# A change to a kernel

A Trainium2 kernel in raw Bass. Each change is traced through the code before it is run; then its result is given, and at the end why.

## The inputs

From the reference program:

~~~python
kernel_name = 'mk_xattn_ffn_d2_seqx_r2_39b8f1'
~~~

The reference program's inputs, by name, type and shape:

~~~text
x: float32 [4, 2048, 512]
ctx_1024: float32 [4, 128, 512]
mask_Bx1xSxS2_bf0: bool [4, 1, 2048, 128]
L0_xattn_Wq: float32 [512, 512]
L0_xattn_bq: float32 [512]
L0_xattn_Wk: float32 [512, 512]
L0_xattn_bk: float32 [512]
L0_xattn_Wv: float32 [512, 512]
L0_xattn_bv: float32 [512]
L0_xattn_Wo: float32 [512, 512]
L0_xattn_bo: float32 [512]
L0_xattn_temperature: float32 [16, 1, 1]
L0_ffn_w1: float32 [2048, 512]
L0_ffn_b1: float32 [2048]
L0_ffn_w2: float32 [512, 2048]
L0_ffn_b2: float32 [512]
L1_xattn_wq_w: float32 [512, 512]
L1_xattn_wq_b: float32 [512]
L1_xattn_wk_w: float32 [512, 512]
L1_xattn_wk_b: float32 [512]
L1_xattn_wv_w: float32 [512, 512]
L1_xattn_wv_b: float32 [512]
L1_xattn_wo_w: float32 [512, 512]
L1_xattn_wo_b: float32 [512]
L1_xattn_ln_g: float32 [512]
L1_xattn_ln_b: float32 [512]
L1_ffn_weight: float32 [512, 512]
L1_ffn_aux_weight1: float32 [512, 512]
L1_ffn_aux_weight2: float32 [512, 512]
L1_ffn_bias: float32 [512]
~~~

## The kernel

This version passes the check below. Parts that the changes do not touch are left out, as marked.

~~~python
import itertools
from contextlib import ExitStack
from typing import NamedTuple
import numpy as np
import concourse.bass as bass
from concourse import mybir
F32, F32R, BF16, U8 = mybir.dt.float32, mybir.dt.float32r, mybir.dt.bfloat16, mybir.dt.uint8
ALU = mybir.AluOpType
ACT = mybir.ActivationFunctionType
AX = mybir.AxisListType.X
RMAX = bass.bass_isa.ReduceOp.max
P = 128
NB, SEQ, D, KEYS = 4, 2048, 512, 128
# ... lines 14 to 16 left out
KC = D // P
FC = F // P
TPG = 4
GPB = SEQ // (TPG * P)
TPB = TPG * GPB
# ... lines 22 to 26 left out
MAGIC = 12582912.0
def f32(ap):
    return ap.bitcast(F32)
# ... lines 30 to 32 left out
    def wait_ge(self, e, i):
        if not isinstance(i, int) or i >= 0:
            e.wait_ge(self.sem, (i + 1) * self.unit)
def row(ap, i):
# ... lines 37 to 40 left out
def three(e, out, a, b, first, last):
    (ah, al), (bh, bl) = a, b
    e.matmul(out, ah, bh, start=first, stop=False)
    e.matmul(out, ah, bl, start=False, stop=False)
    return e.matmul(out, al, bh, start=False, stop=last)
def cut(i):
    return slice(i * P, i * P + P)
def prepare(nc, A, scr, ident, identb):
    with ExitStack() as ctx:
        def sb(name, shape, dt=F32):
            return ctx.enter_context(nc.sbuf_tensor("p_" + name, shape, dt))
        def ev(name, unit=1):
            return Event(scr["sem"]("p_" + name), unit)
        bank = [ctx.enter_context(nc.psum_tensor(f"p_bank{i}", [P, 512], F32)) for i in range(6)]
        bankb = [ctx.enter_context(nc.psum_tensor(f"p_bankb{i}", [P, 1024], BF16)) for i in range(2)]
        raw = [scr["xb"][1], sb("raw", [P, KC, D]), scr["xb"][0]]
        slot = [scr["wo"], scr["wq"], [sb(f"slot{h}", [P, KC, D], F32R) for h in "hl"]]
        ctxT = [sb(f"ctxT{h}", [P, KC, NB * KEYS], F32R) for h in "hl"]
        t1 = ctxT
        k1 = [sb(f"k1{h}", [P, NB, D], F32R) for h in "hl"]
        v1 = [sb(f"v1{h}", [P, NB, D], F32R) for h in "hl"]
        stage = [sb(f"stage{i}", [P, D]) for i in range(4)]
        outs = [[sb(f"outs{i}{h}", [P, D], F32R) for h in "hl"] for i in range(4)]
        bd = [[[sb(f"bd{i}{c}{h}", [P, P], F32R) for h in "hl"] for c in range(KC)] for i in range(2)]
        bdf = [sb(f"bdf{i}", [P, P]) for i in range(KC)]
# ... lines 66 to 80 stand in the diff
            return A["L0_ffn_w1"][i * D:(i + 1) * D, :].rearrange("(j p) n -> p j n", p=P)
        def w2_rows(i):
# ... lines 83 to 100 stand in the diff
        by_act = [sum(k == "m" for k in kinds[:p + 1]) - 1 for p in range(len(kinds))]
        by_dve = [sum(k != "m" for k in kinds[:p + 1]) - 1 for p in range(len(kinds))]
        e_first, e_raw = [[ev(f"first{i}{q}", 16) for q in range(KC)] for i in range(2)], [ev(f"raw{i}", 16) for i in range(ring)]
        e_small, e_rows = ev("small", 16), ev("rows", 16)
        e_zero, e_ident, e_identb, e_ones, e_half, e_diag, e_zeroed = (
# ... lines 106 to 118 stand in the diff
        e_centred, e_share, e_eye = ev("centred"), ev("share"), ev("eye")
        small = [(cols[:, 0, :], A["L0_xattn_bk"].rearrange("(c p) -> p c", p=P)),
# ... lines 121 to 127 stand in the diff
            def product(p, terms, n=D):
                if p >= 6:
                    if kinds[p - 6] == "m":
                        e_copied.wait_ge(e, by_act[p - 6])
                    else:
                        e_gone.wait_ge(e, by_dve[p - 6])
                for i, (a, b) in enumerate(terms):
                    last = three(e, bank[p % 6][:, 0:n], a, b, i == 0, i == len(terms) - 1)
                last.then_inc(*e_prod)
            def turn(q):
                which, i = divmod(q, 4)
                e_quant.wait_ge(e, q)
                e_identb.wait_ge(e, 0)
                for h in range(2):
                    e_turned.wait_ge(e, 2 * (q - 1) + h)
                    for m in (2 * h, 2 * h + 1):
                        for j in range(4):
                            part = qb[q % 3][:, m, cut(j)] if which else qb[q % 3][:, j, cut(m)]
# ... lines 146 to 153 stand in the diff
                e_stlo.wait_ge(e, 12 + b)
                for c in range(KC):
# ... lines 156 to 177 stand in the diff
                for c in range(KC):
                    e_bdl.wait_ge(e, KC * b + c)
# ... lines 180 to 211 stand in the diff
            def chunks():
                for q in range(KC):
                    for n, dst in ((0, ctxT), (1, slot[0])):
                        e_first[n][q].wait_ge(e, 0)
                        e.activation(dst[0][:, q, :], raw[n][:, q, :], ACT.Copy).then_inc(*e_chi)
            def weight(j, p_read):
                i = W_LOAD[j]
                if j == W_CENTRED:
                    e_centred.wait_ge(e, 0)
                else:
                    e_raw[i % ring].wait_ge(e, nth(i))
                e_prod.wait_ge(e, p_read)
                e.activation(slot[W_SLOT[j]][0][:], raw[i % ring][:], ACT.Copy).then_inc(*e_whi)
            def turned(q):
                which, i = divmod(q, 4)
                for h in range(2):
                    e_turn.wait_ge(e, 2 * q + h)
                    if which and h == 0:
                        e_wst[i % 2].wait_ge(e, i // 2 - 1)
                    ms = slice(2 * h, 2 * h + 2)
                    dst = wst[i % 2][:, ms, :] if which else scr["w1"][:, ms, i * D:(i + 1) * D]
                    e.activation(dst, bankb[h][:].rearrange("p (m n) -> p m n", m=2), ACT.Copy).then_inc(*e_turned)
            def staged(n, dst):
                e_gone.wait_ge(e, n)
                e.activation(dst, stage[n % 4][:], ACT.Copy).then_inc(*e_sthi)
            def halve(kind, n, dst):
                p = place[kind][n]
                e_prod.wait_ge(e, p)
                e.activation(dst, bank[p % 6][:], ACT.Copy).then_inc(*e_half_hi)
            def blocks(b):
                for c in range(KC):
                    e_gone.wait_ge(e, by_dve[place["bd"][KC * b + c]])
# ... lines 244 to 273 stand in the diff
                else:
                    e_prod.wait_ge(e, place["mb"][b - 1])
                for c in range(KC):
# ... lines 277 to 283 stand in the diff
                    p = place["m"][KC * b + i]
                    e_prod.wait_ge(e, p)
                    if n < 4:
                        e_stlo.wait_ge(e, 12 + n)
                    else:
                        e_mout[n % 4].wait_ge(e, n // 4 - 1)
# ... lines 290 to 306 stand in the diff
        @block.vector
        def _(e):
            steps = [0]
            def chunks():
                for q in range(KC):
                    for n, dst in ((0, ctxT), (1, slot[0])):
                        e_chi.wait_ge(e, 2 * q + n)
                        e.tensor_tensor(dst[1][:, q, :], raw[n][:, q, :], f32(dst[0][:, q, :]), ALU.subtract).then_inc(*e_clo)
            def weight(j):
                i, dst = W_LOAD[j], slot[W_SLOT[j]]
                e_whi.wait_ge(e, j)
                e.tensor_tensor(dst[1][:], raw[i % ring][:], f32(dst[0][:]), ALU.subtract).then_inc(*e_wlo)
# ... lines 319 to 332 stand in the diff
                steps[0] += 1
            def quantise(q):
                which, i = divmod(q, 4)
                r, scale = raw[Q_LOAD[q] % ring], scr["sw2" if which else "sw1"]
                n, lo = (1, i) if which else (4, 4 * i)
                src = r[:].rearrange("p j n -> p (j n)") if which else r[:]
                inv = am[:, 1, lo:lo + n]
                e_raw[Q_LOAD[q] % ring].wait_ge(e, nth(Q_LOAD[q]))
                after(e.tensor_reduce(am[:, 0, lo:lo + n], src, AX, ALU.max, apply_absolute_value=True))
# ... lines 342 to 355 stand in the diff
                e_sthi.wait_ge(e, n - 4)
                e_stlo.wait_ge(e, n - 4)
                fn(stage[n % 4][:], bank[p % 6][:]).then_inc(*e_gone)
            def biased(kind, bias, n, bs=range(NB)):
                e_rows.wait_ge(e, bias)
                for b in bs:
                    evacuated(kind, b, n + b, lambda o, i: e.tensor_tensor(o, i, rows[:, bias, :], ALU.add))
            def halve(kind, i, n, dst):
                p = place[kind][i]
                e_half_hi.wait_ge(e, n)
                e.tensor_tensor(dst[1], bank[p % 6][:], f32(dst[0]), ALU.subtract).then_inc(*e_gone)
            def blocks(b):
# ... lines 368 to 379 stand in the diff
            e_zeroed.wait_ge(e, 0)
            for j in range(4):
# ... lines 382 to 436 stand in the diff
            for i in range(TPG):
                last = e.bn_stats(st[:, i, :], x0[:, i, :])
            last.then_inc(*e_bn)
# ... lines 440 to 442 left out
            last.then_inc(*e_mv)
            e_mv.wait_ge(e, 0)
            e.tensor_scalar(rs[:, 0:TPG], mv[:, :, 1], LN_EPS, None, ALU.add).then_inc(*e_var)
# ... lines 446 to 454 stand in the diff
            weight(9)
        @block.gpsimd
        def _(e):
            e.memset(ident[:], 0.0).then_inc(*e_zero)
            e_zero.wait_ge(e, 0)
            e.affine_select(out=ident[:], in_=ident[:], compare_op=ALU.not_equal, fill=1.0, base=0, pattern=[[-1, P]],
                            channel_multiplier=1).then_inc(*e_ident)
            e_ident.wait_ge(e, 0)
            e.tensor_copy(identb[:], ident[:]).then_inc(*e_identb)
# ... lines 464 to 469 stand in the diff
            for n in range(8):
                if n >= 4:
                    e_send[n % 4].wait_ge(e, 1)
                low(n, [x[:] for x in outs[n % 4]])
            for b in range(NB):
                low(8 + b, [x[:, b, :] for x in k1])
            for b in range(NB):
                low(12 + b, [x[:, b, :] for x in v1])
            for b in range(NB):
                for i in range(KC):
                    n = (KC + 1) * b + i
                    e_copied.wait_ge(e, KC * b + i)
                    e.tensor_tensor(stage[n % 4][:, cut(i)], stage[n % 4][:, cut(i)], ident[:], ALU.add).then_inc(*e_eye)
# ... lines 483 to 486 left out
        def _(e):
            def load(i):
                r = i % ring
                free = i - ring
                if free in W_LOAD:
                    e_wlo.wait_ge(e, W_LOAD.index(free))
                elif free in Q_LOAD:
                    e_quant.wait_ge(e, Q_LOAD.index(free))
                elif free >= 0:
                    e_clo.wait_ge(e, 2 * (KC - 1) + free)
                e.dma_start(raw[r][:], order[i]).then_inc(*e_raw[r])
            def bias_row(i):
                e.dma_start(rows[:, i % 3, :], A[ROWS[i]].rearrange("(a n) -> a n", a=1).to_broadcast([P, D])).then_inc(*e_rows)
            def send_k(c):
                e_stlo.wait_ge(e, c)
                for h in range(2):
                    e.dma_start(scr["kt"][:, h, :, c, :].rearrange("b p n -> p b n"),
                                f32(outs[c][h][:]).rearrange("p (b n) -> p b n", b=NB)).then_inc(*e_send[c])
            def send_v(b):
                e_stlo.wait_ge(e, 4 + b)
                for h in range(2):
                    e.dma_start(scr["v"][b, h], f32(outs[b][h][:])).then_inc(*e_send[b])
            def send_m(b):
                for i in range(KC + 1):
# ... lines 511 to 513 left out
                    else:
                        e_gone.wait_ge(e, by_dve[place["mb"][b]])
                    e.dma_start(scr["m"][b, :, i, :], stage[n % 4][:]).then_inc(*e_mout[n % 4])
            def send_w2(i):
                u = i % 2
                e_turned.wait_ge(e, 2 * (4 + i) + 1)
                e.dma_start(scr["w2_dram"][:, :, cut(i)], wst[u][:].rearrange("p m (j n) -> p (m j) n", j=4)).then_inc(*e_wst[u])
            for q in range(KC):
# ... lines 522 to 554 stand in the diff
            for i in range(KC):
                e_gone.wait_ge(e, by_dve[place["wc"][i]])
                for h in range(2):
                    e.dma_start(scr["wc"][h, :, i, :], f32(outs[i][h][:])).then_inc(*e_send[i])
            for i in range(4):
                e_send[i].wait_ge(e, 5)
# ... lines 561 to 563 left out
            e_raw[20 % ring].wait_ge(e, nth(20))
            e_raw[21 % ring].wait_ge(e, nth(21))
def body_steps(e, fn, before, after, per=TPB):
    for kk in range(-before, per):
        fn(0, kk)
    with e.Fori(1, NB - 1) as b:
        for kk in range(per):
            fn(b, kk)
    for kk in range(per + after):
        fn(NB - 1, kk)
def there(b, off, per=TPB):
    return not isinstance(b, int) or 0 <= b * per + off < NB * per
def attend(nc, A, scr, ident):
    with ExitStack() as ctx:
        def sb(name, shape, dt=F32):
            return ctx.enter_context(nc.sbuf_tensor("a_" + name, shape, dt))
        def ev(name, unit=1):
            return Event(scr["sem"]("a_" + name), unit)
# ... lines 582 to 599 left out
        bq = sb("bq", [P, KC])
# ... lines 601 to 609 left out
        mvb = sb("mvb", [P, TPB, 2])
        mxb, rsb = sb("mxb", [P, TPB]), sb("rsb", [P, TPB])
        e_const, e_b = ev("const"), ev("bias", 16)
# ... lines 613 to 621 left out
        e_pv, e_vl, e_vs, e_chi, e_clo = ev("pv"), ev("vl"), ev("vs"), ev("chi"), ev("clo")
        e_o, e_xo, e_x1, e_bn1, e_st1 = ev("o"), ev("xbo"), ev("x1"), ev("bn1"), ev("stats1")
        e_mk = ev("mxkept")
        e_ve, e_half, e_v1, e_r1 = ev("var"), ev("half"), ev("var1"), ev("rstd1")
# ... lines 626 to 631 stand in the diff
            return idle_bank[kk + XT] if opening(b, kk) else x_bank
        def last_group(w):
            return isinstance(w, int) and w >= NT - 4
# ... lines 635 to 643 left out
        def _(e):
            def xt(b, kk):
                o = kk + XT
                if not there(b, o):
# ... lines 648 to 651 left out
                if there(b, kk + QUERY):
                    e_qlo.wait_ge(e, b * TPB + kk + QUERY)
                elif not opening(b, kk):
                    e_xlo.wait_ge(e, b * TPB + o - 1)
                bank = x_bank_of(b, kk)
# ... lines 657 to 741 left out
        def _(e):
# ... lines 743 to 751 left out
            def exp(b, kk, t):
# ... lines 753 to 755 left out
                for j in range(4):
                    last = e.activation(pr[:, t, j, :], s_bank[t][:, j * P:j * P + P], ACT.Exp,
                                        bias=nmax[kk % 2][:, t, j:j + 1], accum_out=sums[kk % 2][:, t, j:j + 1])
# ... lines 759 to 806 left out
        def _(e):
# ... lines 808 to 825 left out
            def plo(b, kk, slot):
# ... lines 827 to 830 left out
                at = slice(t * P, t * P + P)
                e.tensor_tensor(pT[1][:, :, at], pt_bank[t % 2][:].rearrange("p (j n) -> p j n", j=4),
                                           f32(pT[0][:, :, at]), ALU.subtract).then_inc(*e_plo)
            def qlo(b, kk):
                o = kk + QUERY
                if not there(b, o):
# ... lines 837 to 841 left out
                e.scalar_tensor_tensor(out=qT[o % 2][1][:], in0=x_bank[:], scalar=bq[:, c:c + 1],
                                                  in1=f32(qT[o % 2][0][:]), op0=ALU.add, op1=ALU.subtract).then_inc(*e_qlo)
            def vsum(b, kk):
                o = kk - VALUE
                if not there(b, o):
                    return
                u = b * TPB + o
                e_clo.wait_ge(e, u - 1)
                for i in range(2):
                    e_vl.wait_ge(e, 2 * u + i)
                    at = slice(64 * i, 64 * i + 64)
                    e.tensor_tensor(cs[at, :], v_bank[i][at, :], vl[at, :], ALU.add).then_inc(*e_vs)
            def x1(b, kk):
                o = kk - ADD
# ... lines 856 to 864 stand in the diff
                e.tensor_tensor_reduce(out=xr[o % 4][:], in0=out_bank(w)[:], in1=xr[o % 4][:], scale=1.0, scalar=-3.0e38,
                                       op0=ALU.add, op1=ALU.max, accum_out=mxb[:, o % TPB:o % TPB + 1]).then_inc(*e_x1)
            def x1_stats(b, kk):
                o = kk - ADD
                if not there(b, o):
# ... lines 870 to 874 left out
                e.memset(tick[:], 0.0)
                e.bn_aggr(mvb[:, o % TPB, :], st1[:]).then_inc(*e_st1)
# ... lines 877 to 888 stand in the diff
                    return
                g, G = o // 4, b * GPB + o // 4
# ... lines 891 to 901 left out
            def norm(b, kk):
                o = kk + NORM
                if o % 4 or not there(b, o):
# ... lines 905 to 913 left out
            def step(b, kk):
# ... lines 915 to 933 left out
                plo(b, kk, 2)
                smax(b, kk, 3)
# ... lines 936 to 942 stand in the diff
            e.memset(eps[:], LN_EPS).then_inc(*e_half)
            e_half.wait_ge(e, 0)
# ... lines 945 to 950 left out
            def prob(b, kk, t):
                if not there(b, kk):
# ... lines 953 to 955 left out
                e.tensor_tensor(p, p, rcp[kk % 2][:, t, :].unsqueeze(2).to_broadcast([P, 4, KEYS]), ALU.mult).then_inc(*e_pn)
            def xbo(b, kk):
                o = kk - WO
                if not there(b, o):
                    return
                e_xr[o % 4].wait_ge(e, b * (TPB // 4) + o // 4)
                e.tensor_tensor(xr[o % 4][:], xr[o % 4][:], bo[:], ALU.add).then_inc(*e_xo)
# ... lines 963 to 980 left out
            def rstd1(b, kk):
# ... lines 982 to 998 left out
        def _(e):
            def load(b, kk):
                o = kk + LOAD
                if o % 4 or not there(b, o):
                    return
                g, G = o // 4, b * GPB + o // 4
                if isinstance(G, int) and G < 2:
                    return
                e_xt.wait_ge(e, 4 * (G - 2) + 3)
                e.dma_start(xb[g % 2][:], row(x_g, G)).then_inc(*e_x[g % 2])
# ... lines 1009 to 1019 left out
            def vals(b, kk):
# ... lines 1021 to 1025 left out
                for h in range(2):
                    src = row(scr["v"], B)[h].rearrange("p (c j n) -> p c j n", c=KC, j=4)
                    for j in range(4):
                        at = 64 * (h ^ (j // 2)) + 32 * (j % 2)
# ... lines 1030 to 1055 left out
def rest(nc, A, scr, ident, identb, out):
    with ExitStack() as ctx:
        def sb(name, shape, dt=F32):
            return ctx.enter_context(nc.sbuf_tensor("f_" + name, shape, dt))
        def ev(name, unit=1):
            return Event(scr["sem"]("f_" + name), unit)
# ... lines 1062 to 1072 left out
        w1, w2, wc, rows, hm = (scr[n] for n in ("w1", "w2", "wch", "rows", "hmax"))
        hq = [w1[:].rearrange("p k (f n) -> p (k f) n", n=512),
              room[:, 0:8, :].bitcast(BF16).rearrange("p a (b n) -> p (a b) n", b=2)]
        xn2, xn3, V = ([room[:, i + j, :] for j in range(2)] for i in (8, 10, 12))
        square, row2 = room[:, 14, :], room[:, 15, :]
        RING, HR = 8, 4
# ... lines 1079 to 1083 left out
        ring = sb("ring", [P, RING, D])
        X = [ring[:, i, :] for i in range(RING)]
# ... lines 1086 to 1095 left out
        e_step, e_top, e_all, e_scale, e_bias = ev("step"), ev("top"), ev("all"), ev("scale"), ev("bias")
# ... lines 1097 to 1133 left out
        def _(e):
# ... lines 1135 to 1170 left out
            def turn(w, e_in, e_read, src, bank, e_done):
                if not 0 <= w < NT:
                    return
                e_in.wait_ge(e, w)
                e_read.wait_ge(e, w - 1)
                for k in range(KC):
                    last = e.transpose(bank[:, cut(k)], src[w % 2][:, cut(k)], ident[:])
                last.then_inc(*e_done)
# ... lines 1179 to 1219 left out
        def _(e):
            def relu(u):
# ... lines 1222 to 1225 left out
                for t in range(TPG):
                    at = slice(TPG * u + t, TPG * u + t + 1)
# ... lines 1228 to 1318 left out
        def _(e):
            steps = itertools.count()
            mean, rstd = scr["mean1"], scr["rstd1"]
            def after(ins):
                ins.then_inc(*e_step)
                e_step.wait_ge(e, next(steps))
            def quantise(u):
                if u >= NG:
                    return
                e_relu.wait_ge(e, u - 1)
                e_t.wait_ge(e, 2 * (u - 2) + 1)
                e.tensor_scalar(xn[u % 2][:], xb[u % 2][:], MAGIC, MAGIC, ALU.add, ALU.subtract).then_inc(*e_xn)
# ... lines 1331 to 1350 left out
            def rounded(n):
# ... lines 1352 to 1427 left out
            after(e.tensor_tensor(mx[:], scr["mx1"][:], mean[:], ALU.subtract))
# ... lines 1429 to 1436 left out
            e.scalar_tensor_tensor(out=scr["qb"][:], in0=mean[:], scalar=-1.0, in1=scr["qa"][:],
                                   op0=ALU.mult, op1=ALU.mult).then_inc(*e_scale)
# ... lines 1439 to 1501 left out
        def _(e):
# ... lines 1503 to 1531 left out
            def biased(w):
                if not 0 <= w < NT:
                    return
                e_xn2.wait_ge(e, w)
                e.tensor_tensor(X[w % RING], X[w % RING], rows[:, 1, :], ALU.add).then_inc(*e_xb)
# ... lines 1537 to 1552 left out
        def _(e):
# ... lines 1554 to 1561 left out
            def keep(u, s):
                if u == group(0) or 4 * (NG - 1 - u) + s in AT_HAND:
                    return
                e_mx.wait_ge(e, PAIRS * u + 2 * s + 1)
                e.dma_start(scr["hidden"][4 * u + s], hf[s][:]).then_inc(*e_keep[s])
# ... lines 1567 to 1582 left out
            def load(w):
                if not 0 <= w < NT:
                    return
                e_out[w % RING].wait_ge(e, w // RING - 1)
                if 4 <= w < 8:
                    e_hq.wait_ge(e, 1)
                e.dma_start(X[w % RING], scr["x1"][TPG * group(w // 4) + w % 4]).then_inc(*e_x[w % RING])
# ... lines 1590 to 1633 left out
def program(nc, A, out):
    def dram(name, shape, dt=F32):
        return nc.dram_tensor(name, shape, dt).ap()
    with ExitStack() as ctx:
        def sb(name, shape, dt=F32):
            return ctx.enter_context(nc.sbuf_tensor(name, shape, dt))
        scr = {"sem": lambda name: nc.alloc_semaphore(name=name)}
# ... lines 1641 to 1647 left out
        scr["mean1"], scr["rstd1"], scr["mx1"] = (sb(n, [P, NT]) for n in ("mean1", "rstd1", "mx1"))
        ident, identb = sb("ident", [P, P]), sb("identb", [P, P], BF16)
        scr["w1"] = sb("w1", [P, KC, F], BF16)
        with ExitStack() as early:
            for name in ("wq", "wo"):
                scr[name] = [early.enter_context(nc.sbuf_tensor(f"{name}{h}", [P, KC, D], F32R)) for h in "hl"]
            scr["xb"] = [early.enter_context(nc.sbuf_tensor(f"xb{i}", [P, TPG, D], F32)) for i in range(2)]
# ... lines 1655 to 1663 left out
        scr["rows"] = sb("rows", [P, 3, D])
# ... lines 1665 to 1689 left out
~~~

## The check

Each version is built for the chip and then run in the instruction-level simulator with its race detector on. The run must end, and the outputs must be finite and agree with the reference within bounds. A version can fail by a data race, a semaphore race, a deadlock, NaN or inf, wrong values, a read of memory that it has not written, or a refusal by the build. The simulator fills memory that was never written with NaN and refuses most reads of bytes that still belong to an earlier tile.

## Change 1, to the kernel above

~~~diff
--- before.py
+++ after.py
@@ -66,15 +66,14 @@
         diag = sb("diag", [P, P])
         cols = sb("cols", [P, 4, KC])
         bqrep = [sb(f"bqrep{h}", [P, KC, P], F32R) for h in "hl"]
-        bqf = sb("bqf", [P, KC, P])
+        dg = sb("dg", [P, KC, P])
         rows = sb("rows", [P, 3, D])
         qb = [sb(f"qb{i}", [P, 4, D], BF16) for i in range(3)]
         wst = [sb(f"wst{i}", [P, 4, D], BF16) for i in range(2)]
         am = sb("am", [P, 2, FC])
-        means, share = sb("means", [P, KC + 1]), sb("share", [P, 1])
+        means, share, whole = sb("means", [P, KC + 1]), sb("share", [P, 1]), sb("whole", [P, 1])
         ones = sb("ones", [P, P])
         st, mv, rs = sb("st", [P, TPG, 6]), sb("mv", [P, TPG, 2]), sb("rs", [P, 2 * TPG])
-        dg = bqf
         def plain(name):
             return A[name].rearrange("(c p) n -> p c n", p=P)
         def w1_rows(i):
@@ -83,18 +82,18 @@
             return A["L0_ffn_w2"][i * P:(i + 1) * P, :].rearrange("p (j n) -> p j n", j=4)
         x_rows = A["x"].rearrange("b (g p t) d -> (b g) p t d", p=P, t=TPG)
         ring = len(raw)
-        order = [plain("ctxT"), plain("WkT0"), plain("WvT0"), plain("WkT1"), w1_rows(0), plain("WvT1"), w1_rows(1),
-                 plain("WoT1"), plain("Wq1"), w1_rows(2), w1_rows(3), w2_rows(0), w2_rows(1), w2_rows(2), plain("A1T"),
-                 plain("A2"), w2_rows(3), plain("WT"), plain("WqT0"), plain("WoT0"), x_rows[0], x_rows[1]]
-        W_LOAD, W_SLOT = (2, 3, 5, 7, 8, 14, 15, 17, 18, 19), (1, 2, 0, 1, 2, 0, 1, 2, 1, 0)
-        W_CENTRED = W_LOAD.index(7)
-        Q_LOAD = (4, 6, 9, 10, 11, 12, 13, 16)
+        order = [plain("ctxT"), plain("WkT0"), plain("WvT0"), plain("WkT1"), plain("WvT1"), w1_rows(0), plain("WoT1"),
+                 plain("Wq1"), w1_rows(1), w1_rows(2), w1_rows(3), w2_rows(0), w2_rows(1), w2_rows(2), plain("A1T"),
+                 w2_rows(3), plain("A2"), plain("WT"), plain("WqT0"), plain("WoT0"), x_rows[0], x_rows[1]]
+        W_LOAD, W_SLOT = (2, 3, 4, 6, 7, 14, 16, 17, 18, 19), (1, 2, 0, 1, 2, 0, 1, 2, 1, 0)
+        W_CENTRED = W_LOAD.index(6)
+        Q_LOAD = (5, 8, 9, 10, 11, 12, 13, 15)
         def nth(i):
             return i // ring - (i % ring < 2)
-        kinds = ["K"] * KC + ["V"] * NB + ["k1"] * NB + ["v1"] * NB + ["bd"] * KC
+        kinds = ["K"] * KC + ["V"] * NB + ["k1"] * NB + ["v1"] * (NB - 1) + ["bd"] * KC + ["v1"]
         for b in range(NB):
             kinds += ["t1"] * KC + ["bd"] * KC * (b + 1 < NB) + ["m"] * KC + ["mb"]
-        kinds += ["t"] * KC + ["wc"] * 2 + ["row"] + ["wc"] * 2
+        kinds += ["t"] * KC + ["row"] + ["wc"] * KC
         place = {}
         for p, kind in enumerate(kinds):
             place.setdefault(kind, []).append(p)
@@ -106,13 +105,13 @@
             ev(n) for n in ("zero", "ident", "identb", "ones", "half", "diag", "zeroed"))
         e_chi, e_clo, e_whi, e_wlo = ev("chunkhi"), ev("chunklo"), ev("weighthi"), ev("weightlo")
         e_rc, e_scale = ev("temprcp"), ev("tempscale")
-        e_bqf, e_bqh, e_bql = ev("bq"), ev("bqhi"), ev("bqlo")
+        e_bqh, e_bql = ev("bqhi"), ev("bqlo")
         e_prod, e_gone, e_copied = ev("product"), ev("bankread"), ev("bankcopied")
         e_sthi, e_stlo = ev("stagehi"), ev("stagelo")
         e_send = [ev(f"send{i}", 16) for i in range(4)]
         e_bdh, e_bdl = ev("bdhi"), ev("bdlo")
         e_half_hi = ev("halvehi")
-        e_step, e_quant = ev("quantstep"), ev("quantised")
+        e_step, e_round, e_quant, e_whole = ev("quantstep"), ev("rounded"), ev("quantised"), ev("whole")
         e_turn, e_turned = ev("turn"), ev("turned")
         e_wst, e_mout = [ev(f"w2out{i}", 16) for i in range(2)], [ev(f"mout{i}", 16) for i in range(4)]
         e_bn, e_mv, e_var, e_rstd, e_dg = ev("bn"), ev("mv"), ev("var"), ev("rstd"), ev("diagonal")
@@ -121,7 +120,7 @@
                  (cols[:, 1, :], A["temp"].rearrange("(c p) -> p c", p=P)),
                  (cols[:, 3, :], A["L1_xattn_wq_b"].rearrange("(c p) -> p c", p=P))]
         ROWS = ("L0_xattn_bv", "L1_xattn_wk_b", "L1_xattn_wv_b", "L1_xattn_wo_b")
-        TURNS, PARTS = ((1,), (2,), (3, 4), (5, 6)), ((1,), (2, 3), (4, 5), (6,))
+        PARTS, AHEAD, BEHIND = ((1, 2), (3, 4), (5, 6), (7,)), (0, 2, 4, 6), (1, 3, 5, None)
         block = ctx.enter_context(nc.Block())
         @block.tensor
         def _(e):
@@ -146,8 +145,8 @@
                             at = (m % 2) * D + j * P
                             last = e.transpose(bankb[h][:, at:at + P], part, identb[:])
                     last.then_inc(*e_turn)
-            def rows_of(kind, s):
-                for b in range(NB):
+            def rows_of(kind, s, bs=range(NB)):
+                for b in bs:
                     product(place[kind][b], [([x[:, q, cut(b)] for x in ctxT], [x[:, q, :] for x in slot[s]])
                                              for q in range(KC)])
             def blocks(b):
@@ -156,22 +155,21 @@
                     lo = min(c * P, D - 2 * P)
                     product(place["bd"][KC * b + c], [([x[:, b, cut(c)] for x in v1], [x[:, b, lo:lo + 2 * P] for x in k1])],
                             2 * P)
-            for c in range(KC):
-                p = place["K"][c]
-                for q in range(KC):
-                    if c == 0:
-                        e_clo.wait_ge(e, 2 * q + 1)
-                    last = three(e, bank[p % 6][:], [x[:, q, cut(c)] for x in slot[0]], [x[:, q, :] for x in ctxT],
+            for q in range(KC):
+                e_clo.wait_ge(e, 2 * q + 1)
+                for c in range(KC):
+                    last = three(e, bank[place["K"][c]][:], [x[:, q, cut(c)] for x in slot[0]], [x[:, q, :] for x in ctxT],
                                  q == 0, q == KC - 1)
-                last.then_inc(*e_prod)
+                    if q == KC - 1:
+                        last.then_inc(*e_prod)
             e_wlo.wait_ge(e, 0)
             rows_of("V", 1)
             e_wlo.wait_ge(e, 1)
             rows_of("k1", 2)
             e_wlo.wait_ge(e, 2)
-            rows_of("v1", 0)
+            rows_of("v1", 0, range(NB - 1))
             blocks(0)
-            turn(0)
+            rows_of("v1", 0, (NB - 1,))
             for b in range(NB):
                 if b == 0:
                     e_wlo.wait_ge(e, 3)
@@ -180,32 +178,33 @@
                     product(place["t1"][KC * b + c], [([x[:] for x in bd[b % 2][c]], [x[:, c, :] for x in slot[1]])])
                 if b + 1 < NB:
                     blocks(b + 1)
+                turn(AHEAD[b])
                 if b == 0:
                     e_wlo.wait_ge(e, 4)
-                    e_bql.wait_ge(e, 0)
                 e_gone.wait_ge(e, by_dve[place["t1"][KC * b + KC - 1]])
                 for i in range(KC):
                     product(place["m"][KC * b + i], [([x[:, c, cut(i)] for x in slot[2]], [x[:, c, :] for x in t1])
                                                      for c in range(KC)])
+                if b == 0:
+                    e_bql.wait_ge(e, 0)
                 product(place["mb"][b], [([x[:, c, :] for x in bqrep], [x[:, c, :] for x in t1]) for c in range(KC)])
-                for q in TURNS[b]:
-                    turn(q)
+                if b + 1 < NB:
+                    turn(BEHIND[b])
             e_wlo.wait_ge(e, 6)
             for i in range(KC):
                 product(place["t"][i], [([x[:, q, cut(i)] for x in slot[0]], [x[:, q, :] for x in slot[1]])
                                         for q in range(KC)])
+            turn(7)
+            p = place["row"][0]
+            e_ones.wait_ge(e, 0)
+            e_dg.wait_ge(e, 0)
+            e_gone.wait_ge(e, by_dve[p - 6])
+            for c in range(KC):
+                last = e.matmul(bank[p % 6][:, cut(c)], ones[:], dg[:, c, :], start=True, stop=True)
+            last.then_inc(*e_prod)
             e_wlo.wait_ge(e, 7)
             e_gone.wait_ge(e, by_dve[place["t"][KC - 1]])
             for i in range(KC):
-                if i == 2:
-                    turn(7)
-                    p = place["row"][0]
-                    e_ones.wait_ge(e, 0)
-                    e_dg.wait_ge(e, 0)
-                    e_gone.wait_ge(e, by_dve[p - 6])
-                    for c in range(KC):
-                        last = e.matmul(bank[p % 6][:, cut(c)], ones[:], dg[:, c, :], start=True, stop=True)
-                    last.then_inc(*e_prod)
                 product(place["wc"][i], [([x[:, q, cut(i)] for x in slot[2]], [x[:, q, :] for x in t1]) for q in range(KC)])
         @block.scalar
         def _(e):
@@ -244,30 +243,36 @@
                     if c == 0 and b >= 2:
                         e_prod.wait_ge(e, place["t1"][KC * (b - 1) - 1])
                     e.activation(bd[b % 2][c][0][:], bdf[c][:], ACT.Copy).then_inc(*e_bdh)
+            def quantised(q):
+                e_round.wait_ge(e, q)
+                e_turn.wait_ge(e, 2 * (q - 3) + 1)
+                e.activation(qb[q % 3][:], raw[Q_LOAD[q] % ring][:], ACT.Identity, bias=whole[:]).then_inc(*e_quant)
             chunks()
-            with nc.allow_non_contiguous_dma(reason="few small vectors"):
-                for o, i in small:
-                    e.dma_start(o, i).then_inc(*e_small)
             weight(0, -1)
+            weight(1, -1)
             for c in range(KC):
-                staged(c, outs[c % 4][0][:])
-            e_bqf.wait_ge(e, 0)
-            e.activation(bqrep[0][:], bqf[:], ACT.Copy).then_inc(*e_bqh)
-            weight(1, -1)
-            for b in range(NB):
+                staged(c, outs[c][0][:])
+            weight(2, place["K"][-1])
+            for b in range(2):
                 e_send[b].wait_ge(e, 1)
                 staged(4 + b, outs[b][0][:])
-            weight(2, place["K"][-1])
-            for b in range(NB):
+            e_whole.wait_ge(e, 0)
+            quantised(0)
+            for b in range(2, NB):
+                e_send[b].wait_ge(e, 1)
+                staged(4 + b, outs[b][0][:])
+            for b in range(2):
                 staged(8 + b, k1[0][:, b, :])
             weight(3, place["V"][-1])
-            for b in range(2):
-                staged(12 + b, v1[0][:, b, :])
+            for b in range(2, NB):
+                staged(8 + b, k1[0][:, b, :])
             weight(4, place["k1"][-1])
-            for b in range(2, NB):
+            for b in range(NB - 1):
                 staged(12 + b, v1[0][:, b, :])
             blocks(0)
-            turned(0)
+            staged(12 + NB - 1, v1[0][:, NB - 1, :])
+            e_small.wait_ge(e, len(small) - 1)
+            e.activation(bqrep[0][:], cols[:, 3, :].unsqueeze(2).to_broadcast([P, KC, P]), ACT.Copy).then_inc(*e_bqh)
             for b in range(NB):
                 if b == 0:
                     e_prod.wait_ge(e, place["v1"][-1])
@@ -277,7 +282,8 @@
                     halve("t1", KC * b + c, t1[0][:, c, :])
                 if b + 1 < NB:
                     blocks(b + 1)
-                else:
+                turned(AHEAD[b])
+                if b + 1 == NB:
                     weight(5, place["v1"][-1])
                 for i in range(KC):
                     n = (KC + 1) * b + i
@@ -290,17 +296,18 @@
                     if n == 0:
                         e_share.wait_ge(e, 0)
                     e.activation(stage[n % 4][:], bank[p % 6][:], ACT.Identity, bias=share[:]).then_inc(*e_copied)
-                if b + 1 == NB:
-                    weight(6, place["t1"][-1])
-                for q in TURNS[b]:
-                    turned(q)
+                    if i in (0, 2) and i // 2 < len(PARTS[b]):
+                        quantised(PARTS[b][i // 2])
+                    if i == 2 and b + 1 == NB:
+                        weight(6, place["t1"][-1])
+                if b + 1 < NB:
+                    turned(BEHIND[b])
             weight(7, place["mb"][-1])
             for i in range(KC):
                 halve("t", i, t1[0][:, i, :])
+            turned(7)
             weight(8, place["t"][-1])
             for i in range(KC):
-                if i == 2:
-                    turned(7)
                 e_send[i].wait_ge(e, 3)
                 halve("wc", i, outs[i][0][:])
             weight(9, place["t"][-1])
@@ -319,14 +326,17 @@
             def centre(i):
                 r = raw[i % ring]
                 e_raw[i % ring].wait_ge(e, nth(i))
-                e_rows.wait_ge(e, 3)
-                e.tensor_reduce(means[:, 0:KC], r[:], AX, ALU.add)
-                after(e.tensor_reduce(means[:, KC:KC + 1], rows[:, 0, :], AX, ALU.add))
-                after(e.tensor_scalar(means[:], means[:], -1.0 / D, None, ALU.mult))
-                e.tensor_scalar(rows[:, 0, :], rows[:, 0, :], means[:, KC:KC + 1], None, ALU.add)
+                after(e.tensor_reduce(means[:, 0:KC], r[:], AX, ALU.add))
+                after(e.tensor_scalar(means[:, 0:KC], means[:, 0:KC], -1.0 / D, None, ALU.mult))
                 for c in range(KC):
                     last = e.tensor_scalar(r[:, c, :], r[:, c, :], means[:, c:c + 1], None, ALU.add)
                 last.then_inc(*e_centred)
+            def centre_row():
+                e_rows.wait_ge(e, 3)
+                mean = means[:, KC:KC + 1]
+                after(e.tensor_reduce(mean, rows[:, 0, :], AX, ALU.add))
+                after(e.tensor_scalar(mean, mean, -1.0 / D, None, ALU.mult))
+                after(e.tensor_scalar(rows[:, 0, :], rows[:, 0, :], mean, None, ALU.add))
             def after(ins):
                 ins.then_inc(*e_step)
                 e_step.wait_ge(e, steps[0])
@@ -342,14 +352,11 @@
                 after(e.tensor_scalar(scale[:, lo:lo + n], am[:, 0, lo:lo + n], Q_EPS, 1.0 / 127.0, ALU.max, ALU.mult))
                 after(e.reciprocal(inv, scale[:, lo:lo + n]))
                 if which:
-                    after(e.tensor_scalar(r[:], r[:], inv, MAGIC, ALU.mult, ALU.add))
+                    e.tensor_scalar(r[:], r[:], inv, MAGIC, ALU.mult, ALU.add).then_inc(*e_round)
                 else:
-                    for j in range(3):
-                        e.tensor_scalar(r[:, j, :], r[:, j, :], am[:, 1, lo + j:lo + j + 1], MAGIC, ALU.mult, ALU.add)
-                    after(e.tensor_scalar(r[:, 3, :], r[:, 3, :], am[:, 1, lo + 3:lo + 4], MAGIC, ALU.mult, ALU.add))
-                after(e.tensor_scalar(r[:], r[:], MAGIC - 128.0, MAGIC + 127.0, ALU.max, ALU.min))
-                e_turn.wait_ge(e, 2 * (q - 3) + 1)
-                e.tensor_scalar(qb[q % 3][:], r[:], MAGIC, None, ALU.subtract).then_inc(*e_quant)
+                    for j in range(4):
+                        last = e.tensor_scalar(r[:, j, :], r[:, j, :], am[:, 1, lo + j:lo + j + 1], MAGIC, ALU.mult, ALU.add)
+                    last.then_inc(*e_round)
             def evacuated(kind, i, n, fn):
                 p = place[kind][i]
                 e_prod.wait_ge(e, p)
@@ -368,12 +375,13 @@
                 for c in range(KC):
                     p = place["bd"][KC * b + c]
                     at = c * P - min(c * P, D - 2 * P)
-                    dst = bd[b % 2][c]
                     e_prod.wait_ge(e, p)
                     e_diag.wait_ge(e, 0)
                     e_bdl.wait_ge(e, KC * (b - 1) + c)
                     e.scalar_tensor_tensor(out=bdf[c][:], in0=bank[p % 6][:, at:at + P], scalar=1.0 / DK, in1=diag[:],
                                            op0=ALU.mult, op1=ALU.mult).then_inc(*e_gone)
+                for c in range(KC):
+                    dst = bd[b % 2][c]
                     e_bdh.wait_ge(e, KC * b + c)
                     e.tensor_tensor(dst[1][:], bdf[c][:], f32(dst[0][:]), ALU.subtract).then_inc(*e_bdl)
             e.memset(diag[:], 0.0).then_inc(*e_zeroed)
@@ -382,55 +390,58 @@
                 last = e.memset(diag[32 * j:32 * j + 32, 32 * j:32 * j + 32], 1.0)
             last.then_inc(*e_diag)
             chunks()
+            weight(0)
+            weight(1)
             e_small.wait_ge(e, len(small) - 1)
             e.reciprocal(cols[:, 2, :], cols[:, 1, :]).then_inc(*e_rc)
             e_rc.wait_ge(e, 0)
             e.tensor_scalar(cols[:, 2, :], cols[:, 2, :], SCALE, None, ALU.mult).then_inc(*e_scale)
             e_scale.wait_ge(e, 0)
             for c in range(KC):
-                if c == 2:
-                    weight(0)
                 evacuated("K", c, c, lambda o, i, c=c: e.tensor_scalar(o, i, cols[:, 0, c:c + 1], cols[:, 2, c:c + 1],
                                                                        ALU.add, ALU.mult))
-            e.tensor_copy(bqf[:], cols[:, 3, :].unsqueeze(2).to_broadcast([P, KC, P])).then_inc(*e_bqf)
-            e_bqh.wait_ge(e, 0)
-            e.tensor_tensor(bqrep[1][:], bqf[:], f32(bqrep[0][:]), ALU.subtract).then_inc(*e_bql)
-            weight(1)
+            weight(2)
+            biased("V", 0, 4, (0, 1))
             quantise(0)
-            biased("V", 0, 4)
-            weight(2)
+            biased("V", 0, 4, (2, 3))
             biased("k1", 1, 8, (0, 1))
             centre(W_LOAD[W_CENTRED])
             biased("k1", 1, 8, (2, 3))
             weight(3)
             biased("v1", 2, 12, (0, 1))
             weight(4)
-            biased("v1", 2, 12, (2, 3))
+            biased("v1", 2, 12, (2,))
             blocks(0)
+            biased("v1", 2, 12, (3,))
             for b in range(NB):
                 for c in range(KC):
                     halve("t1", KC * b + c, KC * b + c, [x[:, c, :] for x in t1])
                 if b + 1 < NB:
                     blocks(b + 1)
-                else:
+                for i, q in enumerate(PARTS[b]):
+                    quantise(q)
+                    if b == 0 and i == 0:
+                        e_bqh.wait_ge(e, 0)
+                        e.tensor_tensor(bqrep[1][:], cols[:, 3, :].unsqueeze(2).to_broadcast([P, KC, P]), f32(bqrep[0][:]),
+                                        ALU.subtract).then_inc(*e_bql)
+                        centre_row()
+                if b + 1 == NB:
                     weight(5)
-                for q in PARTS[b]:
-                    quantise(q)
-                if b + 1 == NB:
+                    e_ident.wait_ge(e, 0)
+                    for c in range(KC):
+                        last = e.tensor_scalar(dg[:, c, :], ident[:], scr["sw2"][:, c:c + 1], None, ALU.mult)
+                    last.then_inc(*e_dg)
                     weight(6)
                 n, p = (KC + 1) * b + KC, place["mb"][b]
                 e_prod.wait_ge(e, p)
                 e_mout[n % 4].wait_ge(e, n // 4 - 1)
-                e_centred.wait_ge(e, 0)
                 e.tensor_tensor(stage[n % 4][:], bank[p % 6][:], rows[:, 0, :], ALU.add).then_inc(*e_gone)
             weight(7)
             for i in range(KC):
                 halve("t", i, 16 + i, [x[:, i, :] for x in t1])
-            quantise(7)
-            e_ident.wait_ge(e, 0)
-            for c in range(KC):
-                last = e.tensor_scalar(dg[:, c, :], ident[:], scr["sw2"][:, c:c + 1], None, ALU.mult)
-            last.then_inc(*e_dg)
+            p = place["row"][0]
+            e_prod.wait_ge(e, p)
+            e.tensor_copy(scr["sw2row"][:], bank[p % 6][:]).then_inc(*e_gone)
             weight(8)
             x0 = raw[20 % ring]
             e_raw[20 % ring].wait_ge(e, nth(20))
@@ -446,9 +457,6 @@
             for i in range(KC):
                 halve("wc", i, 20 + i, [x[:] for x in outs[i]])
                 if i == 1:
-                    p = place["row"][0]
-                    e_prod.wait_ge(e, p)
-                    e.tensor_copy(scr["sw2row"][:], bank[p % 6][:]).then_inc(*e_gone)
                     e_rstd.wait_ge(e, 0)
                     for t in range(TPG):
                         e.tensor_scalar(x0[:, t, :], x0[:, t, :], mv[:, t, 0:1], rs[:, t:t + 1], ALU.subtract, ALU.mult)
@@ -464,6 +472,7 @@
             e.memset(ones[:], 1.0).then_inc(*e_ones)
             e.memset(rs[:, TPG:2 * TPG], -0.5).then_inc(*e_half)
             e.memset(share[:], -1.0 / D).then_inc(*e_share)
+            e.memset(whole[:], -MAGIC).then_inc(*e_whole)
             def low(n, dst):
                 e_sthi.wait_ge(e, n)
                 e.tensor_tensor(dst[1], stage[n % 4][:], f32(dst[0]), ALU.subtract).then_inc(*e_stlo)
@@ -522,33 +531,40 @@
                 for i in range(2):
                     e.dma_start(raw[i][:, q, :], order[i][:, q, :]).then_inc(*e_first[i][q])
             load(2)
+            with nc.allow_non_contiguous_dma(reason="few small vectors"):
+                for o, i in small:
+                    e.dma_start(o, i).then_inc(*e_small)
             load(3)
+            load(4)
             for i in range(3):
                 bias_row(i)
-            load(4)
             load(5)
+            load(6)
             for c in range(KC):
                 send_k(c)
-            load(6)
             load(7)
-            for b in range(NB):
-                send_v(b)
+            send_v(0)
+            send_v(1)
+            load(8)
+            send_v(2)
+            send_v(3)
             bias_row(3)
-            for i in (8, 9, 10, 11):
-                load(i)
+            load(9)
+            load(10)
             send_m(0)
+            load(11)
             load(12)
             send_m(1)
             load(13)
             load(14)
+            send_w2(0)
             send_m(2)
             load(15)
-            send_w2(0)
             load(16)
+            send_w2(1)
             load(17)
+            send_w2(2)
             send_m(3)
-            send_w2(1)
-            send_w2(2)
             for i in (18, 19, 20, 21):
                 load(i)
             send_w2(3)
@@ -626,6 +642,7 @@
         x_g = A["x"].rearrange("b (g p t) d -> (b g) p t d", p=P, t=TPG)
         LOAD, LN_A, LN_B, NORM, XT, QUERY = 10, 8, 7, 6, 5, 1
         VALUE, WO, ADD, STORE = 1, 5, 6, 7
+        HALF = TPB // 2
         def opening(b, kk):
             return isinstance(b, int) and b == 0 and kk + XT < 4
         def x_bank_of(b, kk):
@@ -856,9 +873,10 @@
                 if not there(b, o):
                     return
                 w = b * TPB + o
-                if o % TPB == 0 and there(b, o - 1):
-                    keep(b, o - TPB)
-                    e_mk.wait_ge(e, b + o // TPB - 1)
+                if o % HALF == 0 and there(b, o - TPB):
+                    e_mk.wait_ge(e, b * 2 + o // HALF - 2)
+                if o % HALF == 2 and there(b, o - 2 - HALF):
+                    keep(b, o - 2 - HALF)
                 e_o.wait_ge(e, w)
                 e_xo.wait_ge(e, w)
                 e.memset(tick[:], 0.0)
@@ -877,12 +895,12 @@
                 e_st1.wait_ge(e, w)
                 e.tensor_scalar(rsb[:, o % TPB:o % TPB + 1], mvb[:, o % TPB, 1:2], LN_EPS, None, ALU.add).then_inc(*e_v1)
             def keep(b, off):
-                at = b * TPB + off
-                e_st1.wait_ge(e, at + TPB - 1)
-                e.tensor_copy(scr["mean1"][:, bass.ds(at, TPB)], mvb[:, :, 0])
-                e_r1.wait_ge(e, at + TPB - 1)
-                e.tensor_copy(scr["rstd1"][:, bass.ds(at, TPB)], rsb[:])
-                e.tensor_copy(scr["mx1"][:, bass.ds(at, TPB)], mxb[:]).then_inc(*e_mk)
+                at, s = b * TPB + off, slice(off % TPB, off % TPB + HALF)
+                e_st1.wait_ge(e, at + HALF - 1)
+                e.tensor_copy(scr["mean1"][:, bass.ds(at, HALF)], mvb[:, s, 0])
+                e_r1.wait_ge(e, at + HALF - 1)
+                e.tensor_copy(scr["rstd1"][:, bass.ds(at, HALF)], rsb[:, s])
+                e.tensor_copy(scr["mx1"][:, bass.ds(at, HALF)], mxb[:, s]).then_inc(*e_mk)
             def stats(b, kk, ahead, tiles, group):
                 o = kk + ahead
                 if o % 4 or not there(b, o):
@@ -936,7 +954,7 @@
                 plo(b, kk, 3)
                 x1_stats(b, kk)
             body_steps(e, step, LOAD, STORE)
-            keep(NB - 1, 0)
+            keep(NB - 1, HALF)
         @block.gpsimd
         def _(e):
             e.memset(half[:], -0.5)
~~~

### Trace

1. Hunks in order.
- Buffers: `bqf` becomes `dg` (no longer an alias); `whole` [P,1] is added.
- `order`, `W_LOAD`, `Q_LOAD`, `W_CENTRED` are renumbered. `kinds` moves the fourth `v1` behind the first four `bd`, and `row` before `wc`.
- Semaphores: `e_bqf` goes; `e_round` and `e_whole` come. `TURNS` becomes `AHEAD`/`BEHIND`.
- Tensor engine: `rows_of` takes `bs`; the K loop becomes q-outer; `blocks(0)` moves before the last v1; turns move.
- Scalar: `quantised` is added; `staged`, `weight` and `bqrep` are reordered.
- Vector: `centre` is split, `quantise` is shortened, `blocks` is split into two loops, and the main sequence is reordered.
- GpSimd: a memset of `whole`. Sync: loads and sends are reordered and the small DMAs move there.
- `attend`: `keep` works in halves of `HALF` tiles.

2. New operands. `whole` is written by `e.memset(whole[:], -MAGIC).then_inc(*e_whole)`, and Scalar runs `e_whole.wait_ge(e, 0)` before `quantised(0)`. `dg` is written after `quantise(7)` in b=3 and the tensor engine waits `e_dg`. For `bqrep[0]`, Scalar now reads `cols[:, 3, :]` after `e_small.wait_ge(e, len(small) - 1)`, the full count of three DMAs. The Trainium skill's ScalarE page gives ACTIVATE as func(scale*in+bias), with the bias a [128,1] pointer operand, so adding -MAGIC to a value near MAGIC is exact. All these are legal.

3. Does dropping the clamp change values? The scale is max(|row|)/127 and its reciprocal is multiplied in, so magnitudes reach 127 within a few ulp and round to 127 once MAGIC is added. The clamp had nothing to cut. This closes.

4. Product numbers, by hand: K 0-3, V 4-7, k1 8-11, v1 (b 0..2) 12-14, bd 15-18, v1 (b 3) 19, t1 20-23, bd 24-27, m 28-31, mb 32, and so on; t 68-71, row 72, wc 73-76. No kind before 28 is "m", so `by_dve[p]` equals p up to 27. Vector's `e_gone` increments come as K, V, k1, v1 0-2, `blocks(0)`, v1 3, t1, ...: the same order as the places. At the end they come as t, row, wc, matching as well. Bank reuse in `product` therefore waits on the right counts.

5. K loop, q-outer. It uses banks 0-3, one accumulation group each, with start at q=0. The Trainium skill's PSUM page says a `first_mm` clears only its own bank's bits, so four open groups in four banks do not disturb each other. `e_clo.wait_ge(e, 2 * q + 1)` covers both operands' chunk q. This closes.

6. Ring releases. load(3) has free=0 and load(4) free=1, waiting `e_clo` 6 and 7; load(5) has free=2, `e_wlo` 0; load(6) free=3, `e_wlo` 1; load(7) free=4, `e_wlo` 2; load(8) free=5, `e_quant` 0. On Scalar `quantised(0)` follows staged 4 and 5; on Vector `quantise(0)` follows V 0 and 1. send_v(0) and send_v(1) come before load(8). No cycle is visible in this stretch.

7. The moved staging. Scalar's new order is `for b in range(NB - 1): staged(12 + b, ...)`, then `blocks(0)`, then `staged(12 + NB - 1, v1[0][:, NB - 1, :])`. The unchanged helper is `e_gone.wait_ge(e, n)` followed by `e.activation(dst, stage[n % 4][:], ACT.Copy).then_inc(*e_sthi)`. It uses the stage number n as an index into `e_gone`. Is that still the right count for n=15?
- n=0..14 map to products 0..14, and n equals `by_dve`. Those are right.
- n=15 is v1 b=3, at product 19, so its evacuation is the twentieth `e_gone` increment. The wait asks for sixteen, which is the increment of the first bd (product 15).

8. Could another wait cover the gap? Before it Scalar runs `blocks(0)`, whose `e_gone.wait_ge(e, by_dve[place["bd"][KC * b + c]])` goes up to index 18, a count of 19. That is still one short of 20. Scalar's own copies into `bd` raise `e_bdh` to 4, and then `staged(15)` starts with its wait already met.

On Vector, `blocks(0)` now has the second loop, `e_bdh.wait_ge(e, KC * b + c)`, with four subtractions. Only then comes `biased("v1", 2, 12, (3,))`, which waits for product 19 and writes `stage[3]`. That write waits on `e_sthi` and `e_stlo` at n-4 = 11, not 15. So Vector writes `stage[3]` while nothing orders it against Scalar's read of `stage[3]` for n=15: Scalar waits for no count that includes this write, and Vector waits for no count that includes this read.

9. What follows. After the fourth `e_bdh`, Vector still has at least one subtraction before the write, while Scalar goes straight on. Scalar thus reads n=11's k1 rows, left in `stage[3]`, as the high half of v1 batch 3. GpSimd's `low(15)` needs only `e_sthi` 15 and `e_stlo` order, so its read of `stage[3]` is unordered against Vector's write too. The bytes were written by n=11, so they are neither unwritten nor NaN. The order is missing on any schedule, and the detector meets it as a read against a write. The values for batch 3 would be wrong as well, but only in the final comparison.

10. Remaining places, briefly.
- `quantised(q)` waits `e_round` q and `2 * (q - 3) + 1` of `e_turn`, which protects `qb[q % 3]`. The ring slot is freed by `e_quant`, raised after Scalar's read.
- `centre_row` waits for all four rows. `bias_row(3)` overwrites rows 0 after send_v(3), that is, after `e_stlo` 7 and so after the V evacuations.
- `bqrep[1]` on Vector waits `e_bqh`, and Scalar raises it before the t1 loop, so no cycle forms there.
- `keep` in halves: TPB=16, HALF=8. `keep(b, 0)` at o=10 is the 2b-th `e_mk`; `keep(b, -8)` at o=2 is the (2b-1)-th. The wait `b * 2 + o // HALF - 2` gives 2b-2 at o=0 and 2b-1 at o=8, each already issued. The tail `keep(NB - 1, HALF)` completes the count. This closes.

11. Weighing. The one fault found is certain: `staged(15)` waits for `e_gone` count 16, with 19 already guaranteed, while its data comes with count 20. It is met early in `prepare`, ahead of any output comparison. The forecast is a data race on `stage[3]` between Vector's write and Scalar's read; wrong values would be the later consequence.

Verdict before the run: it fails with a data race (chance of passing: 4 in 100).

### Result

The version failed with a semaphore race.

~~~text
SemaphoreRace: DVE (I-1272) waits for semaphore $112 p_rows >= 16, which can be met by SP (I-1711) (incremented it to 16) and also by SP (I-1713) (incremented it to 48): on hardware the wait may pass after either.
~~~

## Trying a fix

The message says DVE's `p_rows >= 16` can be met by SP's I-1711 (count 16) or I-1713 (count 48). `bias_row(0)` to `bias_row(2)` share `e_rows`, and nothing orders their completions. Formerly `quantise(0)` first waited for load 4, issued behind those rows. Now `biased("V", 0, 4, (0, 1))` precedes it, and `weight(2)` proves only load 4, issued before them. Waiting for all three rows needs no new semaphore and cannot count row 3, which follows `send_v(3)`.

Stale indices remain. Step 7's `staged(15)` needs product 19's count. Moving `row` to product 72 makes `p - 6` 66, an "m" product: `by_dve[66]` stops at product 62, so Scalar's read of bank 0 needs `e_copied` 15.

~~~diff
--- before.py
+++ after.py
@@ -199,5 +199,5 @@
             e_ones.wait_ge(e, 0)
             e_dg.wait_ge(e, 0)
-            e_gone.wait_ge(e, by_dve[p - 6])
+            e_copied.wait_ge(e, by_act[p - 6])
             for c in range(KC):
                 last = e.matmul(bank[p % 6][:, cut(c)], ones[:], dg[:, c, :], start=True, stop=True)
@@ -232,5 +232,6 @@
                     e.activation(dst, bankb[h][:].rearrange("p (m n) -> p m n", m=2), ACT.Copy).then_inc(*e_turned)
             def staged(n, dst):
-                e_gone.wait_ge(e, n)
+                p = (place["K"] + place["V"] + place["k1"] + place["v1"])[n]
+                e_gone.wait_ge(e, by_dve[p])
                 e.activation(dst, stage[n % 4][:], ACT.Copy).then_inc(*e_sthi)
             def halve(kind, n, dst):
@@ -365,5 +366,5 @@
                 fn(stage[n % 4][:], bank[p % 6][:]).then_inc(*e_gone)
             def biased(kind, bias, n, bs=range(NB)):
-                e_rows.wait_ge(e, bias)
+                e_rows.wait_ge(e, 2)
                 for b in bs:
                     evacuated(kind, b, n + b, lambda o, i: e.tensor_tensor(o, i, rows[:, bias, :], ALU.add))
~~~

A wait for 48 counts all three row DMAs, and row 3 is issued only after Vector has used row 0. `staged(15)` now waits for the twentieth bank read, which needs Scalar's `blocks(0)` but not `staged(15)`, so no cycle forms. The row matmul waits for the sixteenth copied bank, likewise already on its way. The remaining risk is another order fault in the many moved lines, some of them resting on left-out code. Chance of passing: 77 in 100.

The patched version passed the check.

The pass bears out the three waits taken together, though the patched version was not run on a chip. No hunk was tested alone, so the `staged` and `row` mends rest on the count in the code. The patch cures the fault. V's first bias add now also waits for the k1 and v1 rows, which it does not read.

## Why change 1 failed

By the Trainium skill's DMA page, when DMAs in flight share one semaphore, a wait for the first one's count can pass before its data has landed, because another DMA's early engine completions fill the count. The words "nothing orders their completions" in the fix hold across engines only: on one engine an increment lands after that engine's earlier writes. So the first 16 can be a mix of the three rows' increments. Before the change the wait in `quantise(0)` kept the order, since it asked for the full count of load 4, a transfer of 128 partitions issued behind the rows, which uses all 16 engines; issue order on SP's queue alone is not enough, since the page denies that completion is FIFO per issuing engine. A chip could read row 0 before all of it has landed; the page reports such stale reads on trn2.

The trace in hindsight. No step visited `e_rows.wait_ge(e, bias)` in `biased`. Of the row transfers, step 10 looked only at `centre_row` and `bias_row(3)`, and step 6 followed the moved loads without asking what Vector had awaited before its V wait. Three `bias_row` calls in a row against a wait for the first one's 16 stood in the kernel before too; what would have shown the fault is that Vector no longer awaits a load issued behind them first.

The `staged(15)` fault of steps 7 to 9 is real in the code: 16 awaited, 20 needed. It comes later than the V wait, so step 11 forecast the wrong fault as the first to be met. The patched version mends it, but no run showed it by itself.

Step 4 holds for `product`, but it missed `row`, whose matmuls are issued outside that helper with a bank wait of their own. Its "Bank reuse" check should have covered each direct use of `by_dve[p - 6]` against the kind at `p - 6`. The patched version mends this place too, again without a run that showed it.

To carry over. When a change moves DMA issues or the waits around them, list for each shared DMA semaphore the transfers that may be in flight at each wait, and check that the wait asks for their full sum, or that each transfer it does not count is ordered after the wait or after the transfers it counts. A partial count is not made safe by issue order on the queue.
